# A change to a kernel

A Trainium2 kernel in Tile for eight cores. Each change is traced through the code before it is run; then its result is given, and at the end why.

## The inputs

From the reference program:

~~~python
kernel_name = 'mk_adj_resnorm_d2_adj_r2_de5e19'
_drawn_inputs = setup_float32
def setup_float32(seed: int=0):
    np.random.seed(seed)
    _w = jnp.asarray
    def _rec_inputs():
        import jax
        import jax.numpy as jnp
        _gk = jax.random.key(0)
        x = -9.806e-05 + 1 * jax.random.normal(jax.random.fold_in(_gk, 1), (2048, 64), jnp.float32)
        _a = jax.random.bernoulli(jax.random.fold_in(_gk, 2), 0.000976562, (2048, 2048))
        _af = _a.astype(jnp.float32)
        adj = _af
        return (x, adj)
    x, adj = _rec_inputs()
    def _L0_gnn_setup():
        import jax, jax.numpy as jnp
        import numpy as np
        N, D_IN, D_OUT = (4096, 64, 64)
        MAX_NEIGH = 100
        DECAY = 0.5
        key = jax.random.key(0)
        k1, k2, k3, k4 = jax.random.split(key, 4)
        stdv = 1.0 / np.sqrt(D_OUT)
        inputs = {'input': jax.random.normal(k1, (N, D_IN), dtype=jnp.float32), 'adj': jax.random.randint(k2, (N, N), 0, 2).astype(jnp.float32), 'weight': jax.random.uniform(k3, (D_IN, D_OUT), minval=-stdv, maxval=stdv, dtype=jnp.float32), 'bias': jax.random.uniform(k4, (D_OUT,), minval=-stdv, maxval=stdv, dtype=jnp.float32)}
        return inputs
    _L0_gnn_all = _L0_gnn_setup()
    _L0_gnn_in = {k: v for k, v in _L0_gnn_all.items() if k in ('weight', 'bias')}
    del _L0_gnn_all
    def _L1_gnn_setup():
        import jax, jax.numpy as jnp
        import numpy as np
        N, D_IN, D_OUT = (8192, 64, 64)
        AVG_DEG = 32.0
        L2_EPS = 1e-12
        key = jax.random.key(0)
        kx, ka, kw, kb = jax.random.split(key, 4)
        X = jax.random.normal(kx, (N, D_IN), dtype=jnp.float32)
        adj = (jax.random.uniform(ka, (N, N)) < AVG_DEG / N).astype(jnp.float32)
        bound = 1.0 / np.sqrt(2 * D_IN)
        W = jax.random.uniform(kw, (2 * D_IN, D_OUT), dtype=jnp.float32, minval=-bound, maxval=bound)
        b = jax.random.uniform(kb, (D_OUT,), dtype=jnp.float32, minval=-bound, maxval=bound)
        return {'X': X, 'adj': adj, 'W': W, 'b': b}
    _L1_gnn_all = _L1_gnn_setup()
    _L1_gnn_in = {k: v for k, v in _L1_gnn_all.items() if k in ('W', 'b')}
    del _L1_gnn_all
    return {'x': x, 'adj': adj, 'L0_gnn_weight': _L0_gnn_in['weight'], 'L0_gnn_bias': _L0_gnn_in['bias'], 'L1_gnn_W': _L1_gnn_in['W'], 'L1_gnn_b': _L1_gnn_in['b']}
def setup_float32(seed=0):
    import zlib
    import numpy as np
    out = dict(_drawn_inputs(seed))
    spreads = {}
    factors = {'L1_gnn_b': 3.942}
    for name, (base, spread) in spreads.items():
        noise = np.random.default_rng([zlib.crc32(name.encode()), seed]).standard_normal(out[name].shape)
        drawn = base * np.exp(spread * noise) if base else spread * noise
        out[name] = jnp.asarray(drawn.astype(out[name].dtype))
    for name, factor in factors.items():
        out[name] = (out[name] * factor).astype(out[name].dtype)
    return out
def setup_inputs():
    return {k: jnp.asarray(v).astype(jnp.bfloat16) for k, v in setup_float32(0).items()}
~~~

## The kernel

This version passes the check below.

~~~python
from concourse import bass, mybir
BF = mybir.dt.bfloat16
F32 = mybir.dt.float32
I16 = mybir.dt.int16
ALU = mybir.AluOpType
ACT = mybir.ActivationFunctionType
ENG = mybir.EngineType
def input_shard_spec():
    return {"adj": (("core_a", "core_b", "hbm"), None)}
def kernel(tc, ins, outs):
    nc = tc.nc
    with tc.sbuf_pool(name="sb", bufs=1) as sb, tc.psum_pool(name="ps", bufs=1) as ps:
        with tc.manual_schedule(engines={ENG.PE, ENG.Activation, ENG.DVE, ENG.SP, ENG.Pool}):
            body(tc, nc, ins, outs, sb, ps)
def body(tc, nc, ins, outs, sb, ps):
    x, adj, w0, b0 = ins["x"], ins["adj"], ins["L0_gnn_weight"], ins["L0_gnn_bias"]
    w1, b1 = ins["L1_gnn_W"], ins["L1_gnn_b"]
    out = outs[0]
    V, S, G, T = nc.vector, nc.scalar, nc.gpsimd, nc.tensor
    one = lambda p, n: nc.const_aps.tensor(1.0, [p, n], BF)
    at = sb.tile([128, 16, 256], BF, name="at")
    for lo, hi in ((12, 16), (6, 12), (0, 6)):
        nc.sync.dma_start_transpose(out=at[:, lo:hi, :], in_=adj[:, 128 * lo:128 * hi])
    wz = sb.tile([128, 256], BF, name="wz")
    V.memset(wz[:], 0.0)
    xs = sb.tile([128, 16, 64], BF, name="xs")
    xo = sb.tile([128, 2, 64], BF, name="xo")
    nc.sync.dma_start(out=xs[:], in_=x[:, :].rearrange("(b p) d -> p b d", p=128))
    pid = nc.sync.partition_id()
    nc.sync.dma_start(out=xo[:], in_=x[bass.ds(pid * 256, 256), :].rearrange("(t p) d -> p t d", p=128))
    G.dma_start(out=wz[0:64, 0:128].rearrange("k (s o) -> k s o", s=2),
                        in_=w1[:, :].rearrange("(s k) o -> k s o", s=2))
    G.dma_start(out=wz[0:64, 128:192], in_=w0[:, :])
    ident = sb.tile([128, 128], BF, name="ident")
    V.memset(ident[:], 0.0)
    tri = sb.tile([128, 128], BF, name="tri")
    V.memset(tri[:], -128.0)
    rx = sb.tile([128, 2, 192], BF, name="rx")
    V.memset(rx[:], 0.0)
    for t in range(2):
        V.memset(rx[64 * t:64 * t + 64, t, 0:64], -1.0 / 64)
    eps1 = sb.tile([128, 1], F32, name="eps1")
    V.memset(eps1[:], 1e-5)
    def diag(ap, n, fill, op, base=0):
        G.affine_select(out=ap, in_=ap, compare_op=op, fill=fill, base=base, pattern=[[-1, n]], channel_multiplier=1)
    diag(ident[:], 128, 1.0, ALU.not_equal)
    diag(tri[:], 128, 0.0, ALU.is_ge)
    diag(tri[:], 128, 12800.0, ALU.not_equal)
    for t in range(2):
        diag(rx[64 * t:64 * t + 64, t, 0:64], 64, 63.0 / 64, ALU.not_equal)
    b0c = sb.tile([128, 1], BF, name="b0c")
    for h in range(2):
        G.dma_start(out=b0c[64 * h:64 * h + 64, :], in_=b0[:].unsqueeze(1))
    b0f = sb.tile([128, 1], F32, name="b0f")
    b1r = sb.tile([1, 64], BF, name="b1r")
    G.dma_start(out=b1r[:], in_=b1[:].unsqueeze(0))
    G.tensor_copy(b0f[:], b0c[:])
    wm = sb.tile([128, 1], F32, name="wm")
    S.activation(out=wm[:], in_=eps1[:], func=ACT.Sqrt)
    pw0 = ps.tile([128, 512], F32, name="pw0", tag="pv", bufs=5)
    def warm(n):
        for _ in range(n):
            T.matmul(pw0[:], lhsT=one(128, 128), rhs=one(128, 512), start=True, stop=True)
    warm(7)
    su = ps.tile([128, 512], F32, name="su", tag="su")
    m = sb.tile([128, 16, 256], BF, name="m")
    w = sb.tile([128, 16, 256], I16, name="w")
    def mask(lo, hi):
        V.tensor_scalar(out=m[:, lo:hi, :], in0=at[:, lo:hi, :], scalar1=0.0, scalar2=None, op0=ALU.not_equal)
    pS = ps.tile([128, 2, 16], F32, name="pS", tag="pG1")
    after = sb.tile([128, 2, 16], BF, name="after")
    def count(lo, hi):
        for b in range(hi - 1, max(lo, 1) - 1, -1):
            for t in range(2):
                T.matmul(pS[:, t, 0:b], lhsT=m[:, b, 128 * t:128 * t + 128], rhs=one(128, b),
                         start=(b == 15 and t == 0), stop=(b == 1), skip_group_check=True)
        hi = min(hi, 15)
        V.tensor_scalar(out=after[:, :, lo:hi], in0=pS[:, :, lo:hi], scalar1=-128.0, scalar2=None, op0=ALU.mult)
    def spread(ap, b):
        for t in range(2):
            T.matmul(ap[:, 128 * t:128 * t + 128], lhsT=after[:, t, b:b + 1].to_broadcast([128, 128]), rhs=ident[:],
                     start=False, stop=True, skip_group_check=True)
    def own(b0_):
        pv = ps.tile([128, 2, 256], F32, name="pv", tag="pv", bufs=5)
        for k in range(2):
            T.matmul(pv[:, k, :], lhsT=tri[:], rhs=m[:, b0_ + k, :], start=(k == 0), stop=(b0_ + k == 15),
                     skip_group_check=True)
        return pv, b0_
    def carry(pvb):
        pv, b0_ = pvb
        for k in (1, 0):
            if b0_ + k < 15:
                spread(pv[:, k, :], b0_ + k)
        return pvb
    def evac(pvb, eng, k0=0, k1=2):
        pv, b0_ = pvb
        if eng is S:
            S.activation(out=w[:, b0_ + k0:b0_ + k1, :], in_=pv[:, k0:k1, :], func=ACT.Relu)
        else:
            V.tensor_scalar(out=w[:, b0_ + k0:b0_ + k1, :], in0=pv[:, k0:k1, :], scalar1=0.0, scalar2=None,
                            op0=ALU.max)
    def agg(t, bs):
        for b in bs:
            for h in range(2):
                T.matmul(pG[t][h * 64:(h + 1) * 64, :], lhsT=xs[:, b + h, :],
                         rhs=w[:, b + h, 128 * t:128 * t + 128].bitcast(BF),
                         start=(b == 14), stop=(b == 0), tile_position=(0, 64 * h))
    mask(14, 16)
    mask(12, 14)
    count(14, 16)
    c14 = own(14)
    cc2 = sb.tile([128, 2, 64], BF, name="cc2")
    S.copy(out=cc2[:], in_=rx[:, 0, 0:64].unsqueeze(1).to_broadcast([128, 2, 64]))
    T.matmul(su[:, 256:384], lhsT=cc2[:].rearrange("k a b -> k (a b)"), rhs=wz[:, 0:128], start=True, stop=True)
    T.matmul(su[:, 384:448], lhsT=wz[:, 128:256], rhs=ident[:, 0:64], start=True, stop=True)
    w0t = sb.tile([128, 2, 64], BF, name="w0t")
    S.copy(out=w0t[:], in_=su[:, 384:448].unsqueeze(1).to_broadcast([128, 2, 64]))
    for t in range(2):
        S.copy(out=rx[64 * t:64 * t + 64, t, 64:192], in_=su[64 * t:64 * t + 64, 256:384])
    count(12, 14)
    c12 = own(12)
    carry(c14)
    T.matmul(su[:, 0:192], lhsT=w0t[:].rearrange("k a b -> k (a b)"), rhs=rx[:, 0, :], start=True, stop=True)
    rg = sb.tile([128, 192], BF, name="rg")
    evac(c14, S)
    evac(carry(c12), S)
    S.copy(out=rg[:], in_=su[:, 0:192])
    mask(8, 12)
    mask(6, 8)
    count(6, 12)
    c10 = own(10)
    c8 = own(8)
    evac(carry(c10), S)
    evac(carry(c8), S)
    c6 = own(6)
    mask(2, 6)
    mask(0, 2)
    carry(c6)
    count(0, 6)
    evac(c6, V)
    c4 = own(4)
    c2 = own(2)
    evac(carry(c4), S)
    evac(carry(c2), V)
    px = su[:, 192:256].bitcast(BF)
    T.transpose(px, xo[:].rearrange("p t d -> p (t d)"), ident[:])
    xt = sb.tile([128, 128], BF, name="xt")
    V.tensor_scalar(out=xt[:], in0=px, scalar1=b0f[:], scalar2=None, op0=ALU.add)
    for b in (1, 0):
        lb = ps.tile([128, 256], F32, name=f"l{b}", tag="pv", bufs=5)
        T.matmul(lb[:], lhsT=tri[:], rhs=m[:, b, :], start=True, stop=False, skip_group_check=True)
        spread(lb[:], b)
        S.activation(out=w[:, b, :], in_=lb[:], func=ACT.Relu)
    pG = [ps.tile([128, 128], F32, name=f"pG{t}", tag=f"pG{t}") for t in range(2)]
    for t in range(2):
        agg(t, range(14, -1, -2))
    U = [ps.tile([128, 192], F32, name=f"U{t}", tag="pv", bufs=5) for t in range(2)]
    gt = [sb.tile([128, 128], BF, name=f"gt{t}") for t in range(2)]
    for t in range(2):
        S.activation(out=gt[t][:], in_=pG[t][:], func=ACT.Copy, scale=float(2 ** 27))
        T.matmul(U[t][:], lhsT=xt[:], rhs=rx[:, t, :], start=True, stop=False)
    for t in range(2):
        T.matmul(U[t][:], lhsT=gt[t][:], rhs=rg[:], start=False, stop=True)
    Z = [ps.tile([128, 64], F32, name=f"Z{t}", tag="pv", bufs=5) for t in range(2)]
    pB = ps.tile([128, 64], F32, name="pB", tag="pv", bufs=5)
    T.matmul(pB[:], lhsT=one(1, 128), rhs=b1r[:], start=True, stop=True)
    pD = ps.tile([128, 2], F32, name="pD", tag="su")
    def degrees(bs):
        for t in range(2):
            for b in bs:
                T.matmul(pD[:, t:t + 1], lhsT=at[:, b, t * 128:(t + 1) * 128], rhs=one(128, 1),
                         start=(t == 0 and b == 0), stop=(b == 15), skip_group_check=True)
    degrees(range(16))
    junk = sb.tile([128, 2, 64], F32, name="junk")
    pair = lambda nm: sb.tile([128, 2], F32, name=nm)
    deg, fl, rd = pair("deg"), pair("fl"), pair("rd")
    mine = [sb.tile([128, 64], BF, name=f"mine{t}") for t in range(2)]
    ss0 = [sb.tile([128, 1], F32, name=f"ss{t}") for t in range(2)]
    r = [sb.tile([128, 1], F32, name=f"r{t}") for t in range(2)]
    for t in range(2):
        S.activation(out=junk[:, t, :], in_=U[t][:, 0:64], func=ACT.Square, accum_out=ss0[t][:])
        S.activation(out=r[t][:], in_=ss0[t][:], func=ACT.Sqrt, scale=1.0 / 64, bias=eps1[:])
        V.reciprocal(r[t][:], r[t][:])
        if t == 0:
            V.tensor_scalar(out=mine[0][:], in0=U[0][:, 128:192], scalar1=r[0][:], scalar2=None, op0=ALU.mult)
    b1b = sb.tile([128, 64], F32, name="b1b")
    V.tensor_copy(b1b[:], pB[:])
    S.activation(out=mine[1][:], in_=U[1][:, 128:192], func=ACT.Copy, scale=r[1][:])
    every = [sb.tile([128, 8, 64], BF, name=f"every{t}") for t in range(2)]
    with tc.collective(replica_groups=[list(range(8))], shared_outs=[every[0][:], every[1][:]], sems=2) as cc:
        for t in range(2):
            cc.remote_dma_broadcast_einops(every[t][:], mine[t][:], remote_sem=cc.sems[t], repeat="R p f -> S p R f")
        for t in range(2):
            cc.wait_inc(cc.sems[t], 16, acquire=[every[t][:]])
    wide = lambda nm, dt: [sb.tile([128, 64], dt, name=f"{nm}{t}") for t in range(2)]
    x1, sx, sxx, al, nsx = wide("x1", F32), pair("sx"), pair("sxx"), pair("al"), pair("nsx")
    for t in range(2):
        S.activation(out=x1[t][:], in_=U[t][:, 0:64], func=ACT.Copy, scale=r[t][:], accum_out=sx[:, t:t + 1])
        S.activation(out=junk[:, t, :], in_=x1[t][:], func=ACT.Square, accum_out=sxx[:, t:t + 1])
    Q, Qb = wide("Q", F32), wide("Qb", BF)
    V.tensor_scalar(out=deg[:], in0=pD[:], scalar1=1.0, scalar2=1.0, op0=ALU.add, op1=ALU.max)
    V.tensor_tensor(out=rd[:, 0:1], in0=deg[:, 0:1], in1=r[0][:], op=ALU.mult)
    V.tensor_tensor(out=rd[:, 1:2], in0=deg[:, 1:2], in1=r[1][:], op=ALU.mult)
    for t in range(2):
        V.scalar_tensor_tensor(out=Q[t][:], in0=b1b[:], scalar=deg[:, t:t + 1], in1=mine[t][:], op0=ALU.mult,
                               op1=ALU.add)
    for t in range(2):
        V.scalar_tensor_tensor(out=Qb[t][:], in0=U[t][:, 64:128], scalar=rd[:, t:t + 1], in1=Q[t][:], op0=ALU.mult,
                               op1=ALU.add)
    for e in range(2):
        for t in range(2):
            for b in range(e, 16, 2):
                T.matmul(Z[t][:], lhsT=at[:, b, t * 128:(t + 1) * 128], rhs=every[e][:, b // 2, :], start=(b == 0),
                         stop=(b == 15))
        if e == 0:
            for t in range(2):
                T.matmul(Z[t][:], lhsT=ident[:], rhs=Qb[t][:], start=False, stop=False)
    sxm = pair("sxm")
    V.tensor_scalar(out=sxm[:], in0=sx[:], scalar1=1.0 / 64, scalar2=None, op0=ALU.mult)
    V.tensor_scalar(out=nsx[:], in0=sx[:], scalar1=-1.0 / 2048, scalar2=None, op0=ALU.mult)
    V.tensor_tensor(out=al[:], in0=sx[:], in1=sxm[:], op=ALU.mult)
    V.tensor_scalar(out=sxx[:], in0=sxx[:], scalar1=64e-5, scalar2=None, op0=ALU.add)
    V.tensor_tensor(out=al[:], in0=sxx[:], in1=al[:], op=ALU.subtract)
    V.scalar_tensor_tensor(out=fl[:], in0=deg[:], scalar=1e-24 / 64, in1=deg[:], op0=ALU.mult, op1=ALU.mult)
    o, u, fin, j1, j2 = wide("o", F32), wide("u", F32), wide("fin", BF), wide("j1", F32), wide("j2", F32)
    so, s2, p2, sm, n, som, A, B, mean, g = [pair(k) for k in (
        "so", "s2", "p2", "sm", "n", "som", "A", "B", "mean", "g")]
    rs = [sb.tile([128, 1], F32, name=f"rs{t}") for t in range(2)]
    full = [sb.tile([32, 8, 256], BF, name=f"full{t}") for t in range(2)]
    def square_sum(t):
        V.scalar_tensor_tensor(out=j1[t][:], in0=o[t][:], scalar=1.0 / 64, in1=o[t][:], op0=ALU.mult, op1=ALU.mult,
                               accum_out=s2[:, t:t + 1])
    def cross_sum(t):
        V.scalar_tensor_tensor(out=j2[t][:], in0=o[t][:], scalar=1.0 / 32, in1=x1[t][:], op0=ALU.mult, op1=ALU.mult,
                               accum_out=p2[:, t:t + 1])
    for t in range(2):
        S.activation(out=o[t][:], in_=Z[t][:], func=ACT.Relu, accum_out=so[:, t:t + 1])
    S.activation(out=g[:], in_=so[:], func=ACT.Square, scale=1.0 / 64)
    square_sum(0)
    cross_sum(0)
    square_sum(1)
    V.tensor_tensor(out=B[:], in0=so[:], in1=nsx[:], op=ALU.mult)
    V.tensor_tensor(out=sm[:], in0=s2[:], in1=fl[:], op=ALU.max)
    S.activation(out=n[:], in_=sm[:], func=ACT.Sqrt, scale=64.0)
    cross_sum(1)
    V.tensor_tensor(out=g[:], in0=s2[:], in1=g[:], op=ALU.subtract)
    V.tensor_tensor(out=A[:], in0=sm[:], in1=al[:], op=ALU.mult)
    V.tensor_tensor(out=B[:], in0=B[:], in1=p2[:], op=ALU.add)
    V.tensor_tensor(out=A[:], in0=A[:], in1=g[:], op=ALU.add)
    for t in range(2):
        S.activation(out=rs[t][:], in_=n[:, t:t + 1], func=ACT.Sqrt, scale=B[:, t:t + 1], bias=A[:, t:t + 1])
    V.tensor_scalar(out=som[:], in0=so[:], scalar1=1.0 / 64, scalar2=None, op0=ALU.mult)
    V.tensor_tensor(out=mean[:], in0=n[:], in1=sxm[:], op=ALU.mult)
    V.scalar_tensor_tensor(out=u[0][:], in0=x1[0][:], scalar=n[:, 0:1], in1=o[0][:], op0=ALU.mult, op1=ALU.add)
    V.tensor_tensor(out=mean[:], in0=mean[:], in1=som[:], op=ALU.add)
    V.scalar_tensor_tensor(out=u[1][:], in0=x1[1][:], scalar=n[:, 1:2], in1=o[1][:], op0=ALU.mult, op1=ALU.add)
    V.reciprocal(rs[0][:], rs[0][:])
    def finish(t):
        V.tensor_scalar(out=fin[t][:], in0=u[t][:], scalar1=mean[:, t:t + 1], scalar2=rs[t][:], op0=ALU.subtract,
                        op1=ALU.mult)
    finish(0)
    V.reciprocal(rs[1][:], rs[1][:])
    finish(1)
    out_v = out[:, :].rearrange("(r t q k) d -> t q r (k d)", r=8, t=2, q=32)
    with tc.collective(replica_groups=[list(range(8))], shared_outs=[full[0][:], full[1][:]], sems=2) as cc:
        for t in range(2):
            cc.remote_dma_broadcast_einops(full[t][:], fin[t][:], remote_sem=cc.sems[t],
                                           repeat="R (q k) d -> S q R (k d)", sizes={"k": 4})
        for t in range(2):
            cc.wait_inc(cc.sems[t], 16, acquire=[full[t][:]])
    for t in range(2):
        nc.sync.dma_start(out=out_v[t], in_=full[t][:])
~~~

## The check

Each version is built for the chip and then run in the instruction-level simulator with its race detector on. The run must end, and the outputs must be finite and agree with the reference within bounds. A version can fail by a data race, a semaphore race, a deadlock, NaN or inf, wrong values, a read of memory that it has not written, or a refusal by the build. The simulator fills memory that was never written with NaN and refuses most reads of bytes that still belong to an earlier tile. Tile gives a tile its slot at its first write; tiles of one tag take their slots in the order in which the code first writes them, while other ready work may be reordered; a deadlock over slots is found when the kernel is built. The race detector takes semaphore waits and drains, with what follows from them, as order. Queue order serves between TensorE's matmuls and transposes, except in the row-tile case below; on another engine it does not order a compute instruction's write after an earlier compute instruction's read, whatever the distance. It also counts as data races, when nothing orders them, two engines on one PSUM bank and 32-partition quadrant, reads included; two matmuls from different row tiles of one tiling mode into one bank and quadrant; and two Pool instructions in which different Q7 cores both read or both write the same 16 partitions, the cores being counted from each operand's start partition. A wait on an engine's compute instruction covers its earlier compute instructions. Most reads of SBUF or PSUM bytes last written under another tensor's name are refused, padding included.

## Change 1, to the kernel above

~~~diff
--- before.py
+++ after.py
@@ -52,8 +52,8 @@
     for h in range(2):
         G.dma_start(out=b0c[64 * h:64 * h + 64, :], in_=b0[:].unsqueeze(1))
     b0f = sb.tile([128, 1], F32, name="b0f")
-    b1r = sb.tile([1, 64], BF, name="b1r")
-    G.dma_start(out=b1r[:], in_=b1[:].unsqueeze(0))
+    b1b = sb.tile([128, 64], BF, name="b1b")
+    G.dma_start(out=b1b[:], in_=b1[:].unsqueeze(0).to_broadcast([128, 64]))
     G.tensor_copy(b0f[:], b0c[:])
     wm = sb.tile([128, 1], F32, name="wm")
     S.activation(out=wm[:], in_=eps1[:], func=ACT.Sqrt)
@@ -159,11 +159,8 @@
     for t in range(2):
         S.activation(out=gt[t][:], in_=pG[t][:], func=ACT.Copy, scale=float(2 ** 27))
         T.matmul(U[t][:], lhsT=xt[:], rhs=rx[:, t, :], start=True, stop=False)
-    for t in range(2):
         T.matmul(U[t][:], lhsT=gt[t][:], rhs=rg[:], start=False, stop=True)
     Z = [ps.tile([128, 64], F32, name=f"Z{t}", tag="pv", bufs=5) for t in range(2)]
-    pB = ps.tile([128, 64], F32, name="pB", tag="pv", bufs=5)
-    T.matmul(pB[:], lhsT=one(1, 128), rhs=b1r[:], start=True, stop=True)
     pD = ps.tile([128, 2], F32, name="pD", tag="su")
     def degrees(bs):
         for t in range(2):
@@ -173,93 +170,87 @@
     degrees(range(16))
     junk = sb.tile([128, 2, 64], F32, name="junk")
     pair = lambda nm: sb.tile([128, 2], F32, name=nm)
-    deg, fl, rd = pair("deg"), pair("fl"), pair("rd")
-    mine = [sb.tile([128, 64], BF, name=f"mine{t}") for t in range(2)]
-    ss0 = [sb.tile([128, 1], F32, name=f"ss{t}") for t in range(2)]
-    r = [sb.tile([128, 1], F32, name=f"r{t}") for t in range(2)]
-    for t in range(2):
-        S.activation(out=junk[:, t, :], in_=U[t][:, 0:64], func=ACT.Square, accum_out=ss0[t][:])
-        S.activation(out=r[t][:], in_=ss0[t][:], func=ACT.Sqrt, scale=1.0 / 64, bias=eps1[:])
+    wide = lambda nm, dt: [sb.tile([128, 64], dt, name=f"{nm}{t}") for t in range(2)]
+    cols = lambda nm: [sb.tile([128, 1], F32, name=f"{nm}{t}") for t in range(2)]
+    mine, P, Qb = wide("mine", BF), wide("P", F32), wide("Qb", BF)
+    ss, r, r2 = cols("ss"), cols("r"), cols("r2")
+    for t in range(2):
+        S.activation(out=junk[:, t, :], in_=U[t][:, 0:64], func=ACT.Square, accum_out=ss[t][:])
+        S.activation(out=r[t][:], in_=ss[t][:], func=ACT.Sqrt, scale=1.0 / 64, bias=eps1[:])
         V.reciprocal(r[t][:], r[t][:])
-        if t == 0:
-            V.tensor_scalar(out=mine[0][:], in0=U[0][:, 128:192], scalar1=r[0][:], scalar2=None, op0=ALU.mult)
-    b1b = sb.tile([128, 64], F32, name="b1b")
-    V.tensor_copy(b1b[:], pB[:])
-    S.activation(out=mine[1][:], in_=U[1][:, 128:192], func=ACT.Copy, scale=r[1][:])
+    S.activation(out=mine[0][:], in_=U[0][:, 128:192], func=ACT.Copy, scale=r[0][:])
+    V.tensor_scalar(out=mine[1][:], in0=U[1][:, 128:192], scalar1=r[1][:], scalar2=None, op0=ALU.mult)
     every = [sb.tile([128, 8, 64], BF, name=f"every{t}") for t in range(2)]
     with tc.collective(replica_groups=[list(range(8))], shared_outs=[every[0][:], every[1][:]], sems=2) as cc:
         for t in range(2):
             cc.remote_dma_broadcast_einops(every[t][:], mine[t][:], remote_sem=cc.sems[t], repeat="R p f -> S p R f")
         for t in range(2):
             cc.wait_inc(cc.sems[t], 16, acquire=[every[t][:]])
-    wide = lambda nm, dt: [sb.tile([128, 64], dt, name=f"{nm}{t}") for t in range(2)]
-    x1, sx, sxx, al, nsx = wide("x1", F32), pair("sx"), pair("sxx"), pair("al"), pair("nsx")
-    for t in range(2):
-        S.activation(out=x1[t][:], in_=U[t][:, 0:64], func=ACT.Copy, scale=r[t][:], accum_out=sx[:, t:t + 1])
-        S.activation(out=junk[:, t, :], in_=x1[t][:], func=ACT.Square, accum_out=sxx[:, t:t + 1])
-    Q, Qb = wide("Q", F32), wide("Qb", BF)
+    x1, al, fl, fla, deg = wide("x1", F32), cols("al"), cols("fl"), cols("fla"), pair("deg")
+    for t in range(2):
+        V.scalar_tensor_tensor(out=P[t][:], in0=U[t][:, 64:128], scalar=r[t][:], in1=b1b[:], op0=ALU.mult, op1=ALU.add)
+        S.activation(out=x1[t][:], in_=U[t][:, 0:64], func=ACT.Copy, scale=r[t][:])
     V.tensor_scalar(out=deg[:], in0=pD[:], scalar1=1.0, scalar2=1.0, op0=ALU.add, op1=ALU.max)
-    V.tensor_tensor(out=rd[:, 0:1], in0=deg[:, 0:1], in1=r[0][:], op=ALU.mult)
-    V.tensor_tensor(out=rd[:, 1:2], in0=deg[:, 1:2], in1=r[1][:], op=ALU.mult)
-    for t in range(2):
-        V.scalar_tensor_tensor(out=Q[t][:], in0=b1b[:], scalar=deg[:, t:t + 1], in1=mine[t][:], op0=ALU.mult,
+    for t in range(2):
+        V.scalar_tensor_tensor(out=Qb[t][:], in0=P[t][:], scalar=deg[:, t:t + 1], in1=mine[t][:], op0=ALU.mult,
                                op1=ALU.add)
     for t in range(2):
-        V.scalar_tensor_tensor(out=Qb[t][:], in0=U[t][:, 64:128], scalar=rd[:, t:t + 1], in1=Q[t][:], op0=ALU.mult,
-                               op1=ALU.add)
+        V.tensor_tensor(out=r2[t][:], in0=r[t][:], in1=r[t][:], op=ALU.mult)
+        V.tensor_scalar(out=fl[t][:], in0=deg[:, t:t + 1], scalar1=1e-24 / 64, scalar2=deg[:, t:t + 1], op0=ALU.mult,
+                        op1=ALU.mult)
+        V.tensor_scalar(out=al[t][:], in0=ss[t][:], scalar1=r2[t][:], scalar2=64e-5, op0=ALU.mult, op1=ALU.add)
+    for t in range(2):
+        V.tensor_tensor(out=fla[t][:], in0=fl[t][:], in1=al[t][:], op=ALU.mult)
+    for t in range(2):
+        T.matmul(Z[t][:], lhsT=ident[:], rhs=Qb[t][:], start=True, stop=False)
     for e in range(2):
         for t in range(2):
             for b in range(e, 16, 2):
-                T.matmul(Z[t][:], lhsT=at[:, b, t * 128:(t + 1) * 128], rhs=every[e][:, b // 2, :], start=(b == 0),
+                T.matmul(Z[t][:], lhsT=at[:, b, t * 128:(t + 1) * 128], rhs=every[e][:, b // 2, :], start=False,
                          stop=(b == 15))
-        if e == 0:
-            for t in range(2):
-                T.matmul(Z[t][:], lhsT=ident[:], rhs=Qb[t][:], start=False, stop=False)
-    sxm = pair("sxm")
-    V.tensor_scalar(out=sxm[:], in0=sx[:], scalar1=1.0 / 64, scalar2=None, op0=ALU.mult)
-    V.tensor_scalar(out=nsx[:], in0=sx[:], scalar1=-1.0 / 2048, scalar2=None, op0=ALU.mult)
-    V.tensor_tensor(out=al[:], in0=sx[:], in1=sxm[:], op=ALU.mult)
-    V.tensor_scalar(out=sxx[:], in0=sxx[:], scalar1=64e-5, scalar2=None, op0=ALU.add)
-    V.tensor_tensor(out=al[:], in0=sxx[:], in1=al[:], op=ALU.subtract)
-    V.scalar_tensor_tensor(out=fl[:], in0=deg[:], scalar=1e-24 / 64, in1=deg[:], op0=ALU.mult, op1=ALU.mult)
     o, u, fin, j1, j2 = wide("o", F32), wide("u", F32), wide("fin", BF), wide("j1", F32), wide("j2", F32)
-    so, s2, p2, sm, n, som, A, B, mean, g = [pair(k) for k in (
-        "so", "s2", "p2", "sm", "n", "som", "A", "B", "mean", "g")]
-    rs = [sb.tile([128, 1], F32, name=f"rs{t}") for t in range(2)]
+    so, g, s2, p2, sm, n, A, a1, mean, rs = [cols(k) for k in (
+        "so", "g", "s2", "p2", "sm", "n", "A", "a1", "mean", "rs")]
     full = [sb.tile([32, 8, 256], BF, name=f"full{t}") for t in range(2)]
     def square_sum(t):
         V.scalar_tensor_tensor(out=j1[t][:], in0=o[t][:], scalar=1.0 / 64, in1=o[t][:], op0=ALU.mult, op1=ALU.mult,
-                               accum_out=s2[:, t:t + 1])
+                               accum_out=s2[t][:])
     def cross_sum(t):
         V.scalar_tensor_tensor(out=j2[t][:], in0=o[t][:], scalar=1.0 / 32, in1=x1[t][:], op0=ALU.mult, op1=ALU.mult,
-                               accum_out=p2[:, t:t + 1])
-    for t in range(2):
-        S.activation(out=o[t][:], in_=Z[t][:], func=ACT.Relu, accum_out=so[:, t:t + 1])
-    S.activation(out=g[:], in_=so[:], func=ACT.Square, scale=1.0 / 64)
+                               accum_out=p2[t][:])
+    def norm(t):
+        V.tensor_scalar(out=sm[t][:], in0=s2[t][:], scalar1=fl[t][:], scalar2=None, op0=ALU.max)
+        V.tensor_scalar(out=a1[t][:], in0=s2[t][:], scalar1=al[t][:], scalar2=fla[t][:], op0=ALU.mult, op1=ALU.max)
+    def var(t):
+        V.tensor_scalar(out=A[t][:], in0=a1[t][:], scalar1=s2[t][:], scalar2=g[t][:], op0=ALU.add, op1=ALU.subtract)
+    def combine(t):
+        V.scalar_tensor_tensor(out=u[t][:], in0=x1[t][:], scalar=n[t][:], in1=o[t][:], op0=ALU.mult, op1=ALU.add)
+    def finish(t):
+        V.tensor_scalar(out=fin[t][:], in0=u[t][:], scalar1=mean[t][:], scalar2=rs[t][:], op0=ALU.subtract,
+                        op1=ALU.mult)
+    for t in range(2):
+        S.activation(out=o[t][:], in_=Z[t][:], func=ACT.Relu, accum_out=so[t][:])
+    for t in range(2):
+        S.activation(out=g[t][:], in_=so[t][:], func=ACT.Square, scale=1.0 / 64)
     square_sum(0)
     cross_sum(0)
     square_sum(1)
-    V.tensor_tensor(out=B[:], in0=so[:], in1=nsx[:], op=ALU.mult)
-    V.tensor_tensor(out=sm[:], in0=s2[:], in1=fl[:], op=ALU.max)
-    S.activation(out=n[:], in_=sm[:], func=ACT.Sqrt, scale=64.0)
+    norm(0)
+    norm(1)
+    for t in range(2):
+        S.activation(out=n[t][:], in_=sm[t][:], func=ACT.Sqrt, scale=64.0)
+    var(0)
+    var(1)
     cross_sum(1)
-    V.tensor_tensor(out=g[:], in0=s2[:], in1=g[:], op=ALU.subtract)
-    V.tensor_tensor(out=A[:], in0=sm[:], in1=al[:], op=ALU.mult)
-    V.tensor_tensor(out=B[:], in0=B[:], in1=p2[:], op=ALU.add)
-    V.tensor_tensor(out=A[:], in0=A[:], in1=g[:], op=ALU.add)
-    for t in range(2):
-        S.activation(out=rs[t][:], in_=n[:, t:t + 1], func=ACT.Sqrt, scale=B[:, t:t + 1], bias=A[:, t:t + 1])
-    V.tensor_scalar(out=som[:], in0=so[:], scalar1=1.0 / 64, scalar2=None, op0=ALU.mult)
-    V.tensor_tensor(out=mean[:], in0=n[:], in1=sxm[:], op=ALU.mult)
-    V.scalar_tensor_tensor(out=u[0][:], in0=x1[0][:], scalar=n[:, 0:1], in1=o[0][:], op0=ALU.mult, op1=ALU.add)
-    V.tensor_tensor(out=mean[:], in0=mean[:], in1=som[:], op=ALU.add)
-    V.scalar_tensor_tensor(out=u[1][:], in0=x1[1][:], scalar=n[:, 1:2], in1=o[1][:], op0=ALU.mult, op1=ALU.add)
+    for t in range(2):
+        S.activation(out=rs[t][:], in_=n[t][:], func=ACT.Sqrt, scale=p2[t][:], bias=A[t][:])
+    for t in range(2):
+        V.tensor_scalar(out=mean[t][:], in0=so[t][:], scalar1=1.0 / 64, scalar2=None, op0=ALU.mult)
+    combine(0)
+    combine(1)
     V.reciprocal(rs[0][:], rs[0][:])
-    def finish(t):
-        V.tensor_scalar(out=fin[t][:], in0=u[t][:], scalar1=mean[:, t:t + 1], scalar2=rs[t][:], op0=ALU.subtract,
-                        op1=ALU.mult)
+    V.reciprocal(rs[1][:], rs[1][:])
     finish(0)
-    V.reciprocal(rs[1][:], rs[1][:])
     finish(1)
     out_v = out[:, :].rearrange("(r t q k) d -> t q r (k d)", r=8, t=2, q=32)
     with tc.collective(replica_groups=[list(range(8))], shared_outs=[full[0][:], full[1][:]], sems=2) as cc:
~~~

### Trace

1. Hunks, in order.
 - `b1r` and its DMA give way to `b1b`, [128,64] BF, loaded by a Pool-queue DMA with a partition-broadcast source.
 - The two `U[t]` matmul loops merge. `pB` (tag `pv`) and its matmul go.
 - The `pair` statistics `sx`, `sxx`, `rd`, `nsx`, `sxm`, `som`, `B` go. `cols` tiles [128,1] F32 replace most of the rest, and `ss` is reused for `al`.
 - `mine[0]` moves to ScalarE and `mine[1]` to VectorE. `P = U*r + b1b` is new.
 - The identity matmul opens `Z[t]` with `start=True`, and every adjacency matmul has `start=False`.
 - The tail is per column: `norm`, `var`, `combine`, `finish`.

2. `b1b`: `b1[:].unsqueeze(0).to_broadcast([128, 64])` gives destination row p the 64 values of b1. Source and destination are both BF, so there is no cast. The Trainium skill's DMA page lets a source repeat; only a destination must name each element once. All 128 x 64 elements are written before `P` reads them, under the name `b1b`. The old F32 `b1b` definition is removed, so there is no clash. The `P` instruction reads U from PSUM (F32) and `b1b` from SBUF (BF): one PSUM tensor input, which is legal.

3. The merged loop. PE now issues U0 start, U0 with gt0, U1 start, U1 with gt1. ScalarE issues gt0, gt1. The second U0 matmul waits for gt0, and U1's for gt1; neither ScalarE copy needs anything from U. U0 and U1 are separate `pv` tiles, hence separate banks, so each `start=True` clears only its own bits. No cycle.

4. Tiles of `pv`, five buffers, in first-write order: pw0, c14, c12, c10, c8, c6, c4, c2, l1, l0, U0, U1, Z0, Z1. Z0 and Z1 need free slots, such as those of c2, whose last access is the VectorE evacuation, and l1, read by a ScalarE Relu. Both come before `agg` can finish. Removing `pB` takes one claimant away. The banks are 5 + `su` + `pG0` + `pG1` = 8, unchanged. No slot deadlock is visible.

5. Is the Z accumulation still sound? `T.matmul(Z[t][:], lhsT=ident[:], rhs=Qb[t][:], start=True, stop=False)` runs for t=0,1. Then e=0 gives b=0,2,..,14 and e=1 gives b=1,..,15, all `start=False`; b=15 closes. Z[t] receives Qb plus 16 block products. PE order serves within a full-array stream, and each Z has its own bank. Qb must be ready before any adjacency product: Qb needs `deg`, from pD, whose `degrees` matmuls are earlier on PE, and `P` and `mine`, from U. None waits for Z or `every`, so PE cannot block on itself.

6. PSUM sharing between engines. U[0] is read by ScalarE (Square, mine[0], x1) and VectorE (P). U[1] is read by ScalarE (Square, x1) and by VectorE (mine[1], P). Could VectorE's P[0] run beside ScalarE's x1[0] on one bank? They are accesses to one tile, and Tile serialises same-bank pairs of different engines within a tensor, inserting the waits; the column split does not evade a bank-level tracker. In each engine's order (S: Square0, Sqrt0, Square1, Sqrt1, mine0, x1_0, x1_1; V: recip0, recip1, mine1, P0, P1) every such edge points forward in program order, so they form no cycle.

7. Waits removed with blocks. The `pB` copy made VectorE wait for PE; nothing else relied on it. `junk` lost its second writes, so its write-after-write pairs go too. `mine[t]` is produced before `cc` broadcasts it, and the later read by Qb is only a read. `every` and `full` keep their `wait_inc(cc.sems[t], 16, ...)` unchanged.

8. New operands. `tensor_scalar` with a pointer and an immediate (`r2`, 64e-5; 1e-24/64, `deg` column), or with two F32 pointers (`al`, `fla`; `s2`, `g`), is within one instruction's scalar budget, and shared dtypes hold. All operands start at partition 0, so no two inputs differ in quadrant. `rs` uses [128,1] F32 scale and bias. Accumulator outputs go to F32 columns. Tile names such as `r20`, `p20`, `s20`, `a10`, `x10` do not collide with `r0`, `ss0` or `P0`.

9. Algebra of `Qb`: (U*r + b1)*deg + mine equals the old U*(deg*r) + (b1*deg + mine).

10. Is dropping the row sum of x1 valid? `rx[..., 0:64]` holds 63/64 on the diagonal and -1/64 off it, both exact in BF. So U's first 64 columns are centred, apart from BF rounding of `rg`. An entry rounds by up to about 2^-8 of itself; averaged over 64 columns the residue is a few 1e-4 of the entry's size. So sx is near zero. Old `al` = sum x1² + 64e-5 - sx²/64; new `al` = ss*r² + 64e-5, the same sum. Old B = p2 - so*sx/2048 becomes p2; old mean = so/64 + n*sx/64 becomes so/64. The differences lie far below BF output rounding.

11. `A`: `a1` = max(s2*al, fl*al) equals max(s2,fl)*al because al > 0; plus s2 minus g matches the old. Can the root go negative? With ‖x1‖ ≈ 8, |n*p2| ≤ n²/4 = 16·sm, while sm*al ≈ 64·sm; the sum stays positive. For an all-zero row, s2=0, p2=0, A ≈ fl*al, and fl ≥ 1.5e-26 is a normal number; the root is near 1e-12 and its reciprocal is finite.

12. Tail order. V: square0, cross0, square1, norm0, norm1, var0, var1, cross1, means, combines, reciprocals, finishes. S: o0, o1, g0, g1, n0, n1, rs0, rs1. var waits for g, which precedes n on S; n waits for norm, before var on V; rs waits for cross1 and var; combine waits for n. No cycle. In-place reciprocals follow the S writes by tracked dependencies.

13. Weighing: no fault was found. The riskiest new access is VectorE's `P` read of U beside ScalarE's reads in that bank, closed by Tile's bank-level serialisation; the riskiest numeric step is the dropped mean, closed by the exact centring block in `rx`. A remaining doubt is whether the builder accepts the DRAM broadcast form. The forecast is a pass.

Verdict before the run: it passes the check (chance of passing: 88 in 100).

### Result

The version passed the check.

## Why change 1 passed

A near version read memory that it had not written, or went out of bounds:

~~~text
concourse.bass_interp.WorkerFailure: Worker process crashed during simulation: 1 (exit code 1), 2 (exit code 1), 3 (exit code 1), 4 (exit code 1), 5 (exit code 1), 6 (exit code 1), 7 (exit code 1), 8 (exit code 1)
Worker 1 raised RuntimeError: Attempt to read data for sbuf tensor sm0_464 (id: 69) accessed memory that's uninitialized
(The other workers' errors are in this exception's `raised`, and on stderr.)
~~~

From that version to this one:

~~~diff
--- before.py
+++ after.py
@@ -233,8 +233,4 @@
     for t in range(2):
         S.activation(out=g[t][:], in_=so[t][:], func=ACT.Square, scale=1.0 / 64)
-    for t in range(2):
-        S.activation(out=n[t][:], in_=sm[t][:], func=ACT.Sqrt, scale=64.0)
-    for t in range(2):
-        S.activation(out=rs[t][:], in_=n[t][:], func=ACT.Sqrt, scale=p2[t][:], bias=A[t][:])
     square_sum(0)
     cross_sum(0)
@@ -242,7 +238,11 @@
     norm(0)
     norm(1)
+    for t in range(2):
+        S.activation(out=n[t][:], in_=sm[t][:], func=ACT.Sqrt, scale=64.0)
     var(0)
     var(1)
     cross_sum(1)
+    for t in range(2):
+        S.activation(out=rs[t][:], in_=n[t][:], func=ACT.Sqrt, scale=p2[t][:], bias=A[t][:])
     for t in range(2):
         V.tensor_scalar(out=mean[t][:], in0=so[t][:], scalar1=1.0 / 64, scalar2=None, op0=ALU.mult)
~~~

Change 1 rewrites the tail per column, and the place that could most easily break is where ScalarE's square roots sit in the code relative to their VectorE producers. Tile derives dependencies from the order in which the code traces accesses: a read depends on writes already traced. Here `norm(0)` and `norm(1)` write `sm[t]` before `S.activation(out=n[t][:], in_=sm[t][:], func=ACT.Sqrt, scale=64.0)` reads it. Likewise `var(0)` and `var(1)` write `A[t]`, and `cross_sum(0)` and `cross_sum(1)` write `p2[t]`, before `S.activation(out=rs[t][:], in_=n[t][:], func=ACT.Sqrt, scale=p2[t][:], bias=A[t][:])`.

The near version traced both ScalarE loops before `square_sum(0)`. No write of `sm[0]` had then been traced, so nothing held the read; the message names exactly that tile, "sbuf tensor sm0_464 ... uninitialized". The read of `sm[0]` by the `n[0]` activation is the first of the moved reads on ScalarE's queue. The `rs` loop, reading `p2` and `A` too early, would likely have failed next (not run).

The rule, a read must follow its write in the code's order, comes from Tile's dependency tracking together with the message. The kernel before the change keeps the same order: `V.tensor_tensor(out=sm[:], ...)` precedes the `n` activation, and the `A` and `B` writes precede `rs`.

On a chip. No chip run of this version is shown, and a pass in the simulator leaves that open.

The trace in hindsight. Step 12 decided it: it lists norm before n, and var and cross1 before rs, although it frames these as waits and does not say that code order creates them. Step 7 holds: `junk[:, t, :]` was written twice per t, by the U Square and the x1 Square, and one write per t remains. The result settles step 13's doubt: the builder accepts the broadcast DMA source. Step 6 rested on Tile's bank tracking, and no race was reported.

To carry over. When a tail is regrouped so that one engine's instructions move past another's in a Tile kernel, check for every moved read that the write of that tile name stands earlier in the code.
